# A change to a kernel

A Trainium2 kernel in raw Bass. Each change is traced through the code before it is run; then its result is given, and at the end why.

## The inputs

From the reference program:

~~~python
kernel_name = 'mk_xattn_ffn_d2_seqx_r8_cf6c20'
~~~

The reference program's inputs, by name, type and shape:

~~~text
x: float32 [2, 512, 128]
ctx_1024: float32 [2, 77, 128]
L0_xattn_Wqkv: float32 [384, 128]
L0_xattn_Wout: float32 [128, 128]
L0_xattn_b_out: float32 [128]
L0_xattn_Wgate: float32 [128, 128]
L0_xattn_b_gate: float32 [128]
L0_xattn_gamma: float32 [128]
L0_xattn_beta: float32 [128]
L0_ffn_Wg: float32 [128, 8]
L0_ffn_bg: float32 [8]
L0_ffn_W1: float32 [8, 128, 512]
L0_ffn_b1: float32 [8, 512]
L0_ffn_W2: float32 [8, 512, 128]
L0_ffn_b2: float32 [8, 128]
L1_xattn_W_Q: float32 [128, 128]
L1_xattn_b_Q: float32 [128]
L1_xattn_W_K: float32 [128, 128]
L1_xattn_b_K: float32 [128]
L1_xattn_W_V: float32 [128, 128]
L1_xattn_b_V: float32 [128]
L1_xattn_W_O: float32 [128, 128]
L1_xattn_b_O: float32 [128]
L1_ffn_router_w: float32 [8, 128]
L1_ffn_w1: float32 [8, 128, 512]
L1_ffn_w2: float32 [8, 512, 128]
~~~

## The kernel

This version passes the check below. Parts that the changes do not touch are left out, as marked.

~~~python
import numpy as np
import concourse.bass as bass
from concourse import mybir
from contextlib import ExitStack
B, T, D = 2, 512, 128
KV = 77
H, DH = 16, 8
P = 128
TILES = B * T // P
TB = T // P
KP = KV + 1
Q4 = 4
# ... lines 13 to 15 left out
ST = 3 * H // Q4 * DH
GT = 2
GROUPS = TILES // GT
GQ = GT * P
UG = H // Q4
UNITS = UG * GROUPS
AHEAD = 2
RING = 4
E, K2 = 8, 2
# ... lines 25 to 33 left out
ROW = D + 1
# ... lines 35 to 37 left out
GATE_DIV = float(np.float32(1.0) / np.float32(1.0 + 1e-6))
# ... lines 39 to 43 left out
C_IOTA = C_MASK + Q4
C_PAIR = C_IOTA + E
C_BROW = C_PAIR + TILES * K2
C_BCOL = C_BROW + TB * KP
C_END = C_BCOL + TB * P
# ... lines 49 to 51 left out
V_END = V_B1 + E * FC
W_FIRST = 5
W_NAMES = ["q0", "q0p", "k0", "k0p", "v0", "out0", "gate0", "q1", "k1", "v1", "o1"]
# ... lines 55 to 67 stand in the diff
              [(-1, "tokens", 0), (-1, "queries", 0), (-1, "tokens", 1), (-1, "tokens", 2), (-1, "queries", 1),
               (-1, "stack", 0), (-1, "tokens", 3), (-1, "queries", 2), (-1, "stack", 1), (0, "queries", 3),
               (1, "stack", 2), (2, "stack", 3)]]
# ... lines 71 to 76 left out
DVE_QUERIES = [[(-1, "rotated", 0), (-1, "keys", 0), (-1, "rotated", 1), (-1, "stack", 0), (-1, "rotated", 2),
                (-1, "bias", 0), (-1, "stack", 1), (0, "rotated", 3), (1, "stack", 2), (1, "stack", 3),
                (3, "keys", 1)],
               [(-1, "sum", 0), (-1, "sum", 1), (-1, "norm", 0), (-1, "sum", 2), (-1, "norm", 1),
                (-1, "sum", 3), (-1, "norm", 2), (-1, "norm", 3), (-1, "low", 0), (-1, "low", 1),
                (-1, "stack", 0), (-1, "low", 2), (-1, "stack", 1), (0, "low", 3), (1, "stack", 2),
                (2, "stack", 3)]]
WEIGHT_TURNS = [[6, 7, 8, 9], [3, 4, 5, 6]]
def at_turn(queries, turn):
    return [(name, g) for when, name, g in queries if when == turn]
def due(steps, u):
    for name, delay in steps.items():
        g, rest = divmod(u - delay - (UG - 1), UG)
# ... lines 90 to 92 left out
        elif rest == 0 and 0 <= g < GROUPS and not (g == GROUPS - 1 and name + "3" in steps):
            yield name, g
def bias_factors():
# ... lines 96 to 98 left out
    def weights(out):
        inv = BN / out
        at = (np.arange(out) + 0.5) * inv - 0.5
        w = np.maximum(0.0, 1.0 - np.abs(at[None, :] - np.arange(BN)[:, None]) / max(inv, 1.0))
# ... lines 103 to 105 left out
    for t in range(TB):
        first = min(max(t * P * BN // T - 1, 0), BN - NEAR)
        yield over_keys[first:first + NEAR], over_tokens[first:first + NEAR, t * P:(t + 1) * P]
def constants():
# ... lines 110 to 117 left out
    for t, (by_key, by_token) in enumerate(bias_factors()):
        for first in (0, LOW):
            c[first:first + NEAR, C_BROW + t * KP:C_BROW + t * KP + KV] = by_key
            c[first:first + NEAR, C_BCOL + t * P:C_BCOL + (t + 1) * P] = by_token
    part = np.arange(P)[:, None]
    own = np.where(part < ST, part // DH % Q4, part - ST)
    c[:, C_MASK:C_MASK + Q4] = own == np.arange(Q4)[None, :]
# ... lines 125 to 128 left out
def two_block_kernel(nc, x, ctx, consts, sq, cols, rows, wg, wr, w1b, w2b, w1d, w2d, out):
# ... lines 130 to 134 left out
    with ExitStack() as stack:
        def sb(name, shape, dt=F32):
            return stack.enter_context(nc.sbuf_tensor(name, shape, dt))
        def sem(name):
            return stack.enter_context(nc.semaphore(name))
# ... lines 140 to 145 left out
        router = sb("router", [P, 2, E])
# ... lines 147 to 150 left out
        ident = sb("ident", [P, P])
        tri = sb("tri", [P, P], BF16)
        ones = sb("ones", [P, P], BF16)
        power = sb("power", [P, TILES])
        hidk = sb("hidk", [P, TILES, K2, ROW])
        hidb = sb("hidb", [P, TILES, D])
        pairu = sb("pairu", [P, E, SC], U32)
        xres = sb("xres", [P, TILES, D])
        hid = sb("hid", [P, TILES, D])
        base = sb("base", [P, TILES, D])
# ... lines 161 to 166 left out
        rstd = sb("rstd", [P, TILES])
        inT = sb("inT", [P, B, T])
# ... lines 169 to 174 left out
        kT = sb("kT", [P, B, KP])
        ropek = sb("ropek", [P, B, KV])
        khi = sb("khi", [P, B, KP], F32R)
        klo = sb("klo", [P, B, KP], F32R)
        krep = sb("krep", [ST, UG, B * KP])
        qst = sb("qst", [P, UG, B * T], F32R)
        kst = sb("kst", [P, B, H, KP], F32R)
        vpad = sb("vpad", [KV, B, H, 32])
        onepad = sb("onepad", [KV, 4, 32])
        peak = sb("peak", [P, 2, GT, Q4])
        probT = sb("probT", [P, RING, Q4, GQ])
        bkey = sb("bkey", [P, TB, KP], F32R)
        btok = sb("btok", [P, TB, P], F32R)
        spare = sb("spare", [1, 4])
        one = sb("one", [1, P])
        attT = sb("attT", [P, B, T])
# ... lines 191 to 193 left out
        ytok = hidb
        gbias = sb("gbias", [P, E])
        logit = sb("logit", [P, TILES, E])
        top = sb("top", [P, TILES, 8])
        topi = sb("topi", [P, TILES, 8], U32)
# ... lines 199 to 204 stand in the diff
        over = sb("over", [P, TILES, K2])
        slotu = sb("slotu", [P, TILES, K2], U32)
        wdif = sb("wdif", [P, TILES])
# ... lines 208 to 222 left out
        ps = stack.enter_context(nc.psum_tensor("ps", [P, 8, 512], F32))
        BS, BK, BNUM, BDEN, BY, BR = 0, 2, 4, 5, 6, 7
        STACK_BANKS = [BS, BK, BY, BNUM]
        def tokens_bank(g):
            return (BR, BNUM)[g % 2]
# ... lines 228 to 249 left out
        s_rstd = sem("rstd_ready")
# ... lines 251 to 254 left out
        s_kvsb = sem("kv_in_sbuf")
# ... lines 256 to 265 left out
        s_qstA = sem("q_stack_half_ACT")
        s_qstD = sem("q_stack_half_DVE")
# ... lines 268 to 279 left out
        s_pv = [sem(f"attended{m}") for m in range(2)]
# ... lines 281 to 286 left out
        s_tanh = sem("gate_tanh")
        s_hbase = sem("residual_ready")
        s_hidk = [sem(f"moe_rows{m}") for m in range(2)]
# ... lines 290 to 295 stand in the diff
        s_dif = [sem(f"weight_difference{m}") for m in range(2)]
        s_wexp = [sem(f"weight_exp{m}") for m in range(2)]
        s_pick = [sem(f"picked{m}") for m in range(2)]
        s_rank = [sem(f"ranks{m}") for m in range(2)]
        s_slot = [sem(f"slots{m}") for m in range(2)]
# ... lines 301 to 333 left out
        def _(sp):
            xt = x.rearrange("b (t p) d -> p (b t) d", p=P)
            sp.dma_start(ctxs[:], ctx.rearrange("b k d -> k b d")).then_inc(s_ctx, 16)
            for b in range(B):
                sp.dma_start(xres[:, TB * b:TB * b + TB, :], xt[:, TB * b:TB * b + TB, :]).then_inc(s_x[b], 16)
# ... lines 339 to 341 left out
            sp.dma_start(row[:], rows.broadcast_to([P, R_END])).then_inc(s_rows, 16)
            sp.dma_start(router[:, 0, :], wg).then_inc(s_rows, 16)
            sp.dma_start(router[:, 1, :], wr).then_inc(s_rows, 16)
# ... lines 345 to 388 left out
            for g in range(GROUPS):
                sp.wait_ge(s_sum[1], GT * (g + 1))
                sp.dma_start(ot[:, GT * g:GT * g + GT, :], xres[:, GT * g:GT * g + GT, :]).then_inc(s_out, 16)
            sp.wait_ge(s_out, 16 * GROUPS)
        @block.gpsimd
        def _(pool):
            pool.memset(power[:], -0.5).then_inc(s_iset, 1)
            pool.memset(ident[:], 0.0).then_inc(s_iset, 1)
            pool.memset(tri[:], 1.0).then_inc(s_iset, 1)
            pool.memset(ones[:], 1.0).then_inc(s_iset, 1)
# ... lines 399 to 408 left out
            def link(ins):
                step[0] += 1
                ins.then_inc(s_pool, 1)
                pool.wait_ge(s_pool, step[0])
            count = [0]
            def deviations(var, parts=P):
# ... lines 415 to 417 left out
                pool.tensor_tensor(rstd[0:parts, var], vare[0:parts, var], power[0:parts, var],
                                   ALU.pow).then_inc(s_rstd, 1)
# ... lines 420 to 423 left out
            def send(m, g):
# ... lines 425 to 428 left out
                for t in range(GT * g, GT * g + GT):
                    for k in range(K2):
                        pool.indirect_dma_start(
                            sent[m], bass.IndirectOffsetOnAxis(ap=slotu[:, t, k:k + 1], axis=0),
                            hidk[:, t, k, :], None, bounds_check=NSLOT - 1, oob_is_err=False).then_inc(s_sent[m], 16)
            def residual(g):
                pool.wait_ge(s_hid[1], g + 1)
                pool.tensor_tensor(base[:, of_group(g), :], xres[:, of_group(g), :], hidk[:, of_group(g), 0, 0:D],
                                   ALU.add).then_inc(s_base, 1)
# ... lines 438 to 442 left out
            def route(m):
                for u in range(UNITS + max(POOL_STEPS[m].values())):
                    if u in WEIGHT_TURNS[m]:
                        low_weights(m, WEIGHT_TURNS[m].index(u))
                    for name, g in due(POOL_STEPS[m], u):
                        if name == "deviation":
                            deviations(of_group(g))
                        elif name == "residual":
                            if m == 1:
                                residual(g)
                        else:
                            send(m, g)
# ... lines 455 to 468 left out
            def rotary_sum(g):
                pool.wait_ge(s_rope, g + 1)
                q = q32[:, g % 2, :]
                pool.tensor_tensor(q, q, ropeb[:, g % 2, :], ALU.add).then_inc(s_qsum, 1)
# ... lines 473 to 481 left out
            pool.affine_select(out=tri[:], in_=tri[:], compare_op=ALU.is_gt, fill=0.0, base=0,
# ... lines 483 to 485 left out
            pool.wait_ge(s_set, 3)
            blocks = ident[:].rearrange("p (j c) -> p j c", j=UG)
            n = ST // 3
# ... lines 489 to 494 stand in the diff
                rotary_sum(g)
                low_queries(g)
            pool.wait_ge(s_rows, 64)
            pool.wait_ge(s_cst, 32)
            for b in range(B):
                s = of_batch(b)
                pool.tensor_tensor(base[:, s, :], xres[:, s, :], hid[:, s, :], ALU.add).then_inc(s_hbase, 1)
                pool.tensor_tensor(hidb[:, s, :], hid[:, s, :],
                                   row[:, R_BOUT:R_BOUT + D].unsqueeze(1).broadcast_to([P, TB, D]),
                                   ALU.subtract).then_inc(s_hbase, 1)
            pool.tensor_copy(hidk[:, :, :, D], cst[:, C_PAIR:C_PAIR + TILES * K2].rearrange("p (t k) -> p t k", k=K2))\
# ... lines 506 to 515 left out
        def _(act):
# ... lines 517 to 520 left out
            for b in range(B):
                own = cst[ST:ST + Q4, C_MASK:C_MASK + Q4].unsqueeze(1).unsqueeze(3).broadcast_to([Q4, UG, Q4, KP])
                act.activation(kst[ST:ST + Q4, b].rearrange("p (j q) k -> p j q k", j=UG), own, ACT.Identity)\
                   .then_inc(s_kones, 1)
            def high_weights(m, k):
                act.wait_ge(s_w1[k], 16 * (m + 1))
                act.copy(w1hi[:, PIECE * k:PIECE * k + PIECE, :], raw[:, k % RAWS]).then_inc(s_w1hi[m], 1)
            def load_table(func, n):
                act.activation(spare[0:1, n:n + 1], one[0:1, 0:1], func)
            def maxima(a, u):
                b, at, j = place(u)
                act.wait_ge(s_pkT[a], u + 1)
                act.copy(qst[ST:ST + Q4, j, at:at + GQ], ps[ST:ST + Q4, BK + u % 2, 0:GQ]).then_inc(s_pkTsb[a], 1)
            def attention(a, u):
# ... lines 535 to 537 left out
                if rest == UG - 1 and 0 <= g < GROUPS:
# ... lines 539 to 541 left out
                    act.copy(numden, ps[:, BNUM:BDEN + 1, 0:GQ]).then_inc(s_nd[a], 1)
# ... lines 543 to 550 left out
            def tanh(a, g):
# ... lines 552 to 554 left out
            def projected(a, g):
                act.wait_ge(s_yz, g + 1)
                act.activation(yT, ps[:, BY, 0:GQ], ACT.Identity, bias=col[:, V_BOUT:V_BOUT + 1]).then_inc(s_yT, 1)
            def copies(m, g):
                act.wait_ge(s_hid[m], g + 1)
                s = slice(GT * g, GT * g + GT)
                act.copy(hidk[:, s, 1, 0:D], hidk[:, s, 0, 0:D]).then_inc(s_hidk[m], 1)
            def turned(m, g):
                act.wait_ge(s_hTp[m], g + 1)
                b, at = divmod(g, GROUPS // B)
                act.copy(inT[:, b, GQ * at:GQ * at + GQ], ps[:, BR, 0:GQ]).then_inc(s_hTsb[m], 1)
# ... lines 566 to 580 left out
            def keys_out(a):
                act.wait_ge(s_krep, a + 1)
                rep = ps[0:ST, BNUM:BNUM + 2, :].rearrange("p i (j c) -> p (i j) c", j=2)
                act.copy(krep[:], rep[:, :, 0:B * KP]).then_inc(s_krepsb, 1)
            def attention_input(a, g):
                act.wait_ge(s_inTp, GROUPS * a + g + 1)
                b, at = divmod(g, GROUPS // B)
# ... lines 588 to 591 left out
                else:
                    act.copy(dst, ps[:, tokens_bank(g), 0:GQ]).then_inc(s_inT, 1)
            def high_queries(a, g):
                if g >= 2:
                    act.wait_ge(s_qrep, GROUPS * a + g - 1)
                if a == 0:
                    act.wait_ge(s_qsum, g + 1)
                    act.copy(qhi[:, g % 2, :], q32[:, g % 2, :]).then_inc(s_qhi, 1)
# ... lines 600 to 603 left out
            def stack_half(a, g):
                act.wait_ge(s_qrep, GROUPS * a + g + 1)
                act.copy(*stacked(g, 0)).then_inc(s_qstA, 1)
            def query_steps(a, turn):
                for name, g in at_turn(ACT_QUERIES[a], turn):
                    if name == "tokens":
                        attention_input(a, g)
                    elif name == "high":
                        high_queries(a, g)
                    elif name == "stack":
                        stack_half(a, g)
                    elif a == 0:
                        keys_out(0)
            for a in range(2):
                query_steps(a, -1)
                load_table(ACT.Exp, 2 + a)
                for u in range(UNITS + max(ACT_STEPS[a].values())):
# ... lines 621 to 624 left out
                    for name, g in due(ACT_STEPS[a], u):
                        steps[name](a, g)
                if a == 0:
                    keys_out(1)
                weights(a)
                load_table(ACT.Silu, a)
# ... lines 631 to 636 stand in the diff
                                for f in range(FC):
                                    act.wait_ge(s_oup, FC * n + f + 1)
                                    if f == 0 and n >= 1:
# ... lines 640 to 644 left out
        def _(dve):
            order = {s_dve: 0, s_oorder: 0}
            def link(ins, on=s_dve):
                order[on] += 1
                ins.then_inc(on, 1)
                dve.wait_ge(on, order[on])
            def variances(src, n, at, parts=P):
                for k in range(n):
                    last = dve.bn_stats(stats[0:parts, at + k, :], src[:, k, :])
                link(last)
                for k in range(n):
                    last = dve.bn_aggr(mv[0:parts, at + k, :], stats[0:parts, at + k, :])
                last.then_inc(s_var, 1)
            group = [0]
            def normed(dst, src, n, at, parts=P):
                group[0] += 1
                dve.wait_ge(s_rstd, group[0])
                for k in range(n):
                    last = dve.tensor_scalar(dst[:, k, :], src[:, k, :], mv[0:parts, at + k, 0:1],
                                             rstd[0:parts, at + k:at + k + 1], ALU.subtract, ALU.mult)
                return last
            def attention(a, u):
                if u < UNITS:
                    dve.wait_ge(s_sc[a], u + 1)
                    s = ps[:, BS:BS + 2, 0:Q4 * KP].rearrange("p i (q k) -> p i q k", q=Q4)[:, :, :, 0:KV]
# ... lines 670 to 672 left out
            def attended(a, g):
                dve.wait_ge(s_nd[a], g + 1)
                b, at = divmod(g, GROUPS // B)
                link(dve.reciprocal(rden, numden[:, 1]))
                dve.tensor_tensor(attT[:, b, GQ * at:GQ * at + GQ], numden[:, 0], rden, ALU.mult)\
                   .then_inc(s_att[a], 1)
            def projected(a, g):
# ... lines 680 to 683 left out
                dve.tensor_tensor(ytok[:, rows_of(g), :], ps[:, BY, GQ:2 * GQ].rearrange("p (t d) -> p t d", t=GT),
                                  hidb[:, rows_of(g), :], ALU.subtract).then_inc(s_yread, 1)
            def residual(a, g):
                s = rows_of(g)
                if a == 0:
                    dve.wait_ge(s_tanh, g + 1)
# ... lines 690 to 704 stand in the diff
                    dve.wait_ge(s_sent[0], 16 * NPAIR // P)
                normed(hidk[:, rows_of(g), 0, 0:D], xres[:, rows_of(g), :], GT, GT * g).then_inc(s_hid[m], 1)
# ... lines 707 to 719 stand in the diff
                for t in range(GT * g, GT * g + GT):
                    last = dve.max_index(topi[:, t, :], top[:, t, :], logit[:, t, :])
                order[s_dve] += 1
                last.then_inc(s_dve, 1)
                dve.tensor_tensor(wdif[:, s], top[:, s, 1], top[:, s, 0], ALU.subtract).then_inc(s_dif[m], 1)
                dve.wait_ge(s_dve, order[s_dve])
                link(dve.tensor_copy(topf[:, s, :], topi[:, s, 0:K2]))
                iota = cst[:, C_IOTA:C_IOTA + E].unsqueeze(1).unsqueeze(1).broadcast_to([P, GT, K2, E])
# ... lines 728 to 733 stand in the diff
                rp = ps[:, BR, P:P + GT * E].rearrange("p (t e) -> p t e", t=GT)
                link(dve.tensor_tensor(ranked[:, s], pick[:, s], rp.unsqueeze(2).broadcast_to([P, GT, K2, E]), ALU.mult))
                link(dve.tensor_reduce(rank[:, s, :], ranked[:, s], AX.X, ALU.add))
                dve.tensor_scalar(over[:, s, :], rank[:, s, :], float(CAP[m]), float(NSLOT), ALU.is_ge, ALU.mult)
                link(dve.scalar_tensor_tensor(out=slot[:, s, :], in0=topf[:, s, :], scalar=float(SLOT),
                                              in1=rank[:, s, :], op0=ALU.mult, op1=ALU.add))
                dve.tensor_tensor(slotu[:, s, :], slot[:, s, :], over[:, s, :], ALU.add).then_inc(s_slot[m], 1)
# ... lines 741 to 746 stand in the diff
                k = kT[:, :, 0:KV]
                if a == 0:
                    kr = ps[:, 2, 256:256 + B * KV].rearrange("p (b k) -> p b k", b=B)
                    cos = cst[:, C_COS:C_COS + KV].unsqueeze(1).broadcast_to([P, B, KV])
                    sin = cst[:, C_SIN:C_SIN + KV].unsqueeze(1).broadcast_to([P, B, KV])
                    link(dve.memset(kT[:, :, KV:KP], 0.0))
                    link(dve.scalar_tensor_tensor(out=k, in0=kp, scalar=SCALE, in1=cos, op0=ALU.mult, op1=ALU.mult))
                    link(dve.scalar_tensor_tensor(out=ropek[:], in0=kr, scalar=SCALE, in1=sin, op0=ALU.mult, op1=ALU.mult))
                    link(dve.tensor_tensor(k, k, ropek[:], ALU.add))
                else:
                    link(dve.tensor_scalar(k, kp, col[:, V_BK:V_BK + 1], SCALE, ALU.add, ALU.mult))
                link(dve.tensor_copy(khi[:], kT[:]))
# ... lines 759 to 761 left out
                for b in range(B):
                    v = ps[0:KV, 3, b * D:(b + 1) * D].rearrange("p (g j d) -> p g j d", g=4, j=4)
                    for j in range(4):
# ... lines 765 to 767 left out
                        else:
                            bv = row[0:KV, R_BV:R_BV + D].rearrange("p (g j d) -> p g j d", g=4, j=4)
                            last = dve.tensor_tensor(dst, v[:, :, j, :], bv[:, :, j, :], ALU.add)
                last.then_inc(s_kvfree, 1)
            def stack_keys(a, b):
                dve.wait_ge(s_krepsb, a + 1)
                own = cst[0:ST, C_MASK:C_MASK + Q4].unsqueeze(1).unsqueeze(3).broadcast_to([ST, UG, Q4, KP])
                dve.tensor_tensor(kst[0:ST, b].rearrange("p (j q) k -> p j q k", j=UG),
                                  krep[:, :, b * KP:(b + 1) * KP].unsqueeze(2).broadcast_to([ST, UG, Q4, KP]), own,
                                  ALU.mult).then_inc(s_kvsb, 1)
            def next_context(m, g):
                if g == GROUPS - 1:
                    dve.wait_ge(s_ctxT, 2)
                    dve.tensor_copy(kinT[:], ps[:, BS, 0:B * KV].rearrange("p (b k) -> p b k", b=B)).then_inc(s_kin, 1)
            def next_parts(m, g):
                if g == GROUPS - 1:
                    keys_and_values(1)
            def next_keys(m, g):
# ... lines 786 to 788 left out
            steps = dict(attended=attended, projected=projected, residual=residual, hidden=hidden,
                         choose=choose, slots=slots, next_context=next_context, next_parts=next_parts,
                         next_keys=next_keys)
            def queries(g):
                at = GQ * (g % (GROUPS // B))
# ... lines 794 to 797 left out
                dve.tensor_tensor(ropeb[:, g % 2, :], ps[:, queries_bank(g), GQ:2 * GQ], cst[:, C_SIN + at:C_SIN + at + GQ],
                                  ALU.mult).then_inc(s_rope, 1)
# ... lines 800 to 806 left out
            def stack_half(a, g):
                dve.wait_ge(s_qrep, GROUPS * a + g + 1)
                dve.tensor_copy(*stacked(g, 1)).then_inc(s_qstD, 1)
# ... lines 810 to 844 left out
            def combine(m, g):
# ... lines 846 to 854 left out
                for t in tiles:
                    dve.scalar_tensor_tensor(out=xres[:, t, :], in0=got[:, t, 1, :], scalar=wtok[:, t, 1:2],
                                             in1=norm[:, t, :], op0=ALU.mult, op1=ALU.add).then_inc(s_sum[m], 1)
# ... lines 858 to 861 left out
            def attention_norm(g):
                normed(norm[:, rows_of(g), :], xres[:, rows_of(g), :], GT, GT * g).then_inc(s_norm, 1)
            def bias_parts():
                dve.wait_ge(s_cstb, 16)
                by_key = cst[:, C_BROW:C_BROW + TB * KP].rearrange("p (t k) -> p t k", t=TB)
                dve.tensor_copy(btok[:], cst[:, C_BCOL:C_BCOL + TB * P].rearrange("p (t k) -> p t k", t=TB)).then_inc(s_bfac, 1)
# ... lines 868 to 874 left out
            for b in range(B):
                dve.wait_ge(s_x[b], 16)
                variances(xres[:, TB * b:TB * b + TB, :], TB, TB * b)
            for b in range(B):
                s = slice(TB * b, TB * b + TB)
                normed(hid[:, s, :], xres[:, s, :], TB, TB * b).then_inc(s_h, 1)
                dve.wait_ge(s_h, b + 1)
                variances(hid[:, s, :], TB, TB * b)
            dve.wait_ge(s_cst, 32)
            dve.wait_ge(s_ctxT, 1)
            dve.tensor_scalar(kinT[:], ps[:, 0, 0:B * KV].rearrange("p (b k) -> p b k", b=B),
                              col[:, V_GAMMA:V_GAMMA + 1], col[:, V_BETA:V_BETA + 1], ALU.mult, ALU.add)\
               .then_inc(s_kin, 1)
            for b in range(B):
                s = slice(TB * b, TB * b + TB)
                normed(norm[:, s, :], hid[:, s, :], TB, TB * b).then_inc(s_norm, 1)
                if b == 0:
                    keys_and_values(0)
            def query_steps(a, turn):
                for name, g in at_turn(DVE_QUERIES[a], turn):
                    if name == "sum":
                        before_attention(g)
                    elif name == "norm":
                        attention_norm(g)
                    elif name == "rotated":
                        queries(g)
                    elif name == "low":
                        low_queries(g)
                    elif name == "stack":
                        stack_half(a, g)
                    elif name == "keys":
                        stack_keys(0, g)
                    else:
                        bias_parts()
# ... lines 909 to 914 stand in the diff
                for name, g in due(DVE_STEPS[0], u):
                    steps[name](0, g)
            experts(0)
            with overflows(dve):
                link(dve.tensor_tensor(ranked[:], pick[:], over[:].unsqueeze(3).broadcast_to([P, TILES, K2, E]),
                                       ALU.mult), s_oorder)
                link(dve.tensor_tensor(ranked[:], ranked[:], wtok[:].unsqueeze(3).broadcast_to([P, TILES, K2, E]),
                                       ALU.mult), s_oorder)
                link(dve.tensor_tensor(wover[:], ranked[:, :, 0, :], ranked[:, :, 1, :], ALU.add), s_oorder)
                link(dve.tensor_scalar(wover[:], wover[:], 1.0 / NSLOT, None, ALU.mult), s_oorder)
                for e in range(E):
                    b2 = row[:, R_B2 + e * D:R_B2 + (e + 1) * D].unsqueeze(1).broadcast_to([P, TB, D])
                    for b in range(B):
                        dve.wait_ge(s_odown, B * e + b + 1)
                        y = ytok[:, 0:TB, :]
                        dve.tensor_tensor(y, ps[:, 4, :].rearrange("p (t d) -> p t d", t=TB), b2, ALU.add)\
                           .then_inc(s_osum, 1)
                        dve.wait_ge(s_osum, B * e + b + 1)
                        for k in range(TB):
                            t = TB * b + k
                            last = dve.scalar_tensor_tensor(out=xres[:, t, :], in0=y[:, k, :], scalar=wover[:, t, e:e + 1],
                                                            in1=xres[:, t, :], op0=ALU.mult, op1=ALU.add)
                        link(last, s_oorder)
            query_steps(1, -1)
            for u in range(UNITS + max(DVE_STEPS[1].values())):
                attention(1, u)
                query_steps(1, u)
                for name, g in due(DVE_STEPS[1], u):
# ... lines 943 to 947 left out
        def _(pe):
            def warm_up(n, bank=BR):
                for _ in range(n):
                    pe.matmul(ps[:, bank, 0:GQ], ident[:], blank[:, 0:2, 0:D], start=True, stop=True)
            def transposed(bank, src, n, parts=P):
                for k in range(n):
                    last = pe.matmul(ps[:, bank, k * parts:(k + 1) * parts], src(k), ident[0:parts, 0:parts],
                                     start=True, stop=True, is_transpose=True)
                return last
            def scores(a, u):
                b, at, j = place(u)
                if j == 0:
                    pe.wait_ge(s_qstA, GROUPS * a + u // UG + 1)
                    pe.wait_ge(s_qstD, GROUPS * a + u // UG + 1)
# ... lines 962 to 976 left out
            def shifted_scores(a, u):
                b, at, j = place(u)
                pe.wait_ge(s_pkTsb[a], u + 1)
                if u == 0:
                    pe.wait_ge(s_qstA, GROUPS * a + 2)
                    pe.wait_ge(s_qstD, GROUPS * a + 2)
# ... lines 983 to 986 left out
                for q in range(Q4):
# ... lines 988 to 990 left out
                    for i in range(GT if a == 0 else 0):
                        t = (at // P + i) % TB
                        o = GQ * (q % 2) + i * P
                        last = pe.matmul(ps[0:KP, BK + q // 2, o:o + P], bkey[0:LOW + NEAR, t, :],
                                         btok[0:LOW + NEAR, t, :], start=False, stop=(i == GT - 1))
                last.then_inc(s_st[a], 1)
            def attend(a, u):
                b, at, j = place(u)
                pe.wait_ge(s_exp[a], u + 1)
                if u == 0:
                    pe.wait_ge(s_qstA, GROUPS * (a + 1))
                    pe.wait_ge(s_qstD, GROUPS * (a + 1))
# ... lines 1003 to 1005 left out
                for bank in (BNUM, BDEN):
                    for q in range(Q4):
                        w = vpad[:, b, Q4 * q + j, :] if bank == BNUM else onepad[:, j, :]
# ... lines 1009 to 1011 left out
            def project(a, g):
# ... lines 1013 to 1015 left out
                b, at = divmod(g, GROUPS // B)
                q0 = GQ * at
                if a == 0:
                    pe.matmul(ps[:, BY, 0:GQ], weight("out0"), attT[:, b, q0:q0 + GQ], start=True, stop=True)
                for k in range(GT):
                    o = (GQ if a == 0 else 0) + k * D
                    last = pe.matmul(ps[:, BY, o:o + D], attT[:, b, q0 + k * P:q0 + (k + 1) * P],
                                     weight("out0" if a == 0 else "o1"), start=True, stop=True)
                last.then_inc(s_yz, 1)
            def gate(a, g):
                pe.wait_ge(s_yT, g + 1)
                pe.wait_ge(s_yread, g + 1)
                for k in range(GT):
                    z = ps[:, BY, k * D:(k + 1) * D]
                    pe.matmul(z, one[:], row[0:1, R_BGATE:R_BGATE + D], start=True, stop=False)
# ... lines 1031 to 1044 stand in the diff
                    last = pe.matmul(ps[:, BR, k * E:(k + 1) * E], inT[:, b, q0:q0 + P], router[:, m, :],
                                     start=True, stop=True)
# ... lines 1047 to 1061 stand in the diff
                names = (("k0", 0), ("k0p", 256)) if a == 0 else (("k1", 0),)
                for name, at in names:
                    pe.matmul(ps[:, 2, at:at + B * KV], weight(name), kinT[:].rearrange("p b k -> p (b k)"),
# ... lines 1065 to 1069 left out
            def stack_k(a):
                pe.wait_ge(s_ksplit, a + 1)
                n = ST // 3
                for j in range(UG):
                    for i, part in enumerate((khi, khi, klo)):
                        last = pe.matmul(ps[n * i:n * i + n, BNUM + j // 2, 256 * (j % 2):256 * (j % 2) + B * KP],
                                         ident[:, n * j:n * j + n], part[:].bitcast(F32).rearrange("p b k -> p (b k)"),
                                         start=True, stop=True)
                last.then_inc(s_krep, 1)
            def next_context(m, g):
                if g == GROUPS - 1:
                    pe.wait_ge(s_peak[0], UNITS)
                    transposed(BS, lambda k: ctxs[:, k, :], B, KV).then_inc(s_ctxT, 1)
            def next_parts(m, g):
# ... lines 1084 to 1086 left out
            def next_keys(m, g):
                if g == GROUPS - 1:
                    pe.wait_ge(s_nd[0], GROUPS)
                    stack_k(1)
            steps = dict(project=project, gate=gate, turn=turn, logits=logits, ranks=ranks, next_context=next_context,
                         next_parts=next_parts, next_keys=next_keys)
            def stack_q(a, g):
                pe.wait_ge(s_qlo, GROUPS * a + g + 1)
                if a == 0 and g == 1:
                    pe.wait_ge(s_kvfree, 1)
                for j in range(UG):
                    for i, part in enumerate((qhi, qlo)):
# ... lines 1099 to 1101 left out
            def tokens_in(a, g):
# ... lines 1103 to 1105 left out
                elif g == 1:
                    pe.wait_ge(s_krepsb, a + 1)
                transposed(tokens_bank(g), lambda k: norm[:, GT * g + k, :], GT).then_inc(s_inTp, 1)
            def project_q(a, g):
                b, at = divmod(g, GROUPS // B)
                q = inT[:, b, GQ * at:GQ * at + GQ]
# ... lines 1112 to 1118 left out
            def query_steps(a, turn):
                for name, g in at_turn(PE_QUERIES[a], turn):
                    if name == "tokens":
                        tokens_in(a, g)
                    elif name == "queries":
                        project_q(a, g)
                    elif name == "keys":
# ... lines 1126 to 1128 left out
            def attention(a):
                query_steps(a, -1)
                scores(a, 0)
                query_steps(a, 0)
                maxima(a, 0)
                scores(a, 1)
                query_steps(a, 1)
                for u in range(UNITS + max(PE_STEPS[a].values())):
                    if u < UNITS:
                        shifted_scores(a, u)
                    query_steps(a, u + 2)
                    if u + 1 < UNITS:
                        maxima(a, u + 1)
                    if u + 2 < UNITS:
                        scores(a, u + 2)
                    if AHEAD <= u < UNITS + AHEAD:
                        attend(a, u - AHEAD)
                    if u >= UNITS + AHEAD:
# ... lines 1147 to 1149 left out
            def experts(m):
# ... lines 1151 to 1157 left out
                def rows_in(e):
# ... lines 1159 to 1161 left out
                    for c in range(SC):
                        n = chunk_rows(EVEN[m], c)
                        last = pe.matmul(ps[:, e % 2, c * P:c * P + n], xe[0:n, e, c, 0:D], ident[0:n, 0:n],
                                         start=True, stop=True, is_transpose=True)
                    last.then_inc(s_xT[m], 1)
                def up(e):
                    pe.wait_ge(s_xTsb[m], e + 1)
                    for f in range(FC):
# ... lines 1170 to 1172 left out
                        parts = ((w1hi, xhi), (w1hi, xlo), (w1lo, xhi))
                        for i, (w, x) in enumerate(parts):
                            last = pe.matmul(ps[:, 2 + n % 4, 0:EVEN[m]], w[:, e, f * P:(f + 1) * P],
                                             x[:, e % 2, 0:EVEN[m]], start=(i == 0), stop=(i == len(parts) - 1))
# ... lines 1177 to 1201 left out
            pe.wait_ge(s_sq, 16)
            project_kv(0)
            pe.wait_ge(s_set, 11)
# ... lines 1205 to 1214 stand in the diff
                        for f in range(FC):
                            if n >= 1:
                                pe.wait_ge(s_osilu, FC * (n - 1) + f + 1)
                            for i, w in enumerate((w1hi, w1lo)):
                                last = pe.matmul(ps[:, f, :], w[:, e, f * P:(f + 1) * P].bitcast(F32), inT[:, b, :],
# ... lines 1220 to 1224 left out
                        for k in range(TB):
# ... lines 1226 to 1235 left out
def grouped(w):
    return w.reshape(-1, Q4, H // Q4, DH).transpose(0, 2, 1, 3).reshape(-1, D)
# ... lines 1238 to 1271 left out
~~~

## The check

Each version is built for the chip and then run in the instruction-level simulator with its race detector on. The run must end, and the outputs must be finite and agree with the reference within bounds. A version can fail by a data race, a semaphore race, a deadlock, NaN or inf, wrong values, a read of memory that it has not written, or a refusal by the build. The simulator fills memory that was never written with NaN and refuses most reads of bytes that still belong to an earlier tile.

## Change 1, to the kernel above

~~~diff
--- before.py
+++ after.py
@@ -55,13 +55,13 @@
 PE_STEPS = [dict(gate3=5, project=4, gate=7, turn=9, logits=10, ranks=11, next_context=8, next_parts=10,
                  next_keys=11, turn3=7, logits3=9, ranks3=10),
             dict(project=4, turn=7, logits=7, ranks=9)]
-DVE_STEPS = [dict(attended=5, projected3=6, residual3=7, hidden3=9, projected=8, residual=9, hidden=10,
-                  choose=12, slots=13, next_context=11, next_parts=13, next_keys=14, choose3=11, slots3=12),
-             dict(attended=5, residual=7, hidden=8, choose=10, slots=11)]
-ACT_STEPS = [dict(projected3=4, tanh3=5, projected=5, tanh=7, copies=8, turned=9),
-             dict(copies=9, turned=7)]
-POOL_STEPS = [dict(deviation=10, residual=12, send=15),
-              dict(deviation=5, residual=7, send=10)]
+DVE_STEPS = [dict(attended=5, projected3=6, residual3=7, projected=8, residual=9, choose=12, hidden=12, slots=13,
+                  next_context=11, next_parts=13, next_keys=14, choose3=11, hidden3=11, slots3=12),
+             dict(attended=5, residual=7, choose=10, hidden=10, slots=11)]
+ACT_STEPS = [dict(projected3=4, tanh3=5, projected=5, tanh=7, turned=9, copies=11),
+             dict(turned=7, copies=10)]
+POOL_STEPS = [dict(deviation=10, residual=13, send=15),
+              dict(deviation=5, residual=9, send=10)]
 PE_QUERIES = [[(-1, "tokens", 0), (-1, "queries", 0), (-1, "keys", 0), (-1, "tokens", 1), (-1, "tokens", 2),
                (-1, "queries", 1), (-1, "stack", 0), (-1, "queries", 2), (-1, "tokens", 3), (-1, "stack", 1),
                (0, "queries", 3), (1, "stack", 2), (2, "stack", 3)],
@@ -199,6 +199,8 @@
         topf = sb("topf", [P, TILES, K2])
         pick = sb("pick", [P, TILES, K2, E])
         picked = sb("picked", [P, TILES, E], BF16)
+        before = sb("before", [P, GROUPS, E], BF16)
+        centre = attT[:, 1, 0:P]
         ranked = sb("ranked", [P, TILES, K2, E])
         rank = sb("rank", [P, TILES, K2])
         slot = sb("slot", [P, TILES, K2])
@@ -290,6 +292,12 @@
         s_base = sem("base_ready")
         s_pair = [sem(f"pair_numbers{m}") for m in range(2)]
         s_hid = [sem(f"moe_input{m}") for m in range(2)]
+        s_xnew = [sem(f"residual_stream{m}") for m in range(2)]
+        s_centre = sem("centring_matrix")
+        s_rout = sem("routers_centred")
+        s_counts = [sem(f"counts_before{m}") for m in range(2)]
+        s_oturn = sem("overflow_input_T")
+        s_oturned = sem("overflow_input_T_sbuf")
         s_hTp = [sem(f"moe_input_T{m}") for m in range(2)]
         s_hTsb = [sem(f"moe_input_T_sbuf{m}") for m in range(2)]
         s_log = [sem(f"logits{m}") for m in range(2)]
@@ -489,6 +497,7 @@
             pool.tensor_copy(sel[:, 0, :, 0:n], blocks).then_inc(s_set, 1)
             pool.tensor_copy(sel[:, 1, :, n:2 * n], blocks).then_inc(s_set, 1)
             pool.tensor_copy(sel[:, 0, :, 2 * n:3 * n], blocks).then_inc(s_set, 1)
+            pool.tensor_scalar_add(centre, ident[:], -1.0 / D).then_inc(s_centre, 1)
             for b in range(B):
                 deviations(of_batch(b))
             for g in range(GROUPS):
@@ -631,6 +640,9 @@
                 experts(a)
                 if a == 0:
                     with overflows(act):
+                        for b in range(B):
+                            act.wait_ge(s_oturn, b + 1)
+                            act.copy(inT[:, b, :], ps[:, BR - b, :]).then_inc(s_oturned, 1)
                         for e in range(E):
                             for b in range(B):
                                 n = B * e + b
@@ -690,15 +702,16 @@
                     dve.wait_ge(s_yread, g + 1)
                     link(dve.scalar_tensor_tensor(out=ytok[:, s, :], in0=norm[:, s, :], scalar=1.0, in1=ytok[:, s, :],
                                                   op0=ALU.add, op1=ALU.mult))
-                    link(dve.scalar_tensor_tensor(out=xres[:, s, :], in0=ytok[:, s, :], scalar=0.5, in1=base[:, s, :],
-                                                  op0=ALU.mult, op1=ALU.add))
+                    dve.scalar_tensor_tensor(out=xres[:, s, :], in0=ytok[:, s, :], scalar=0.5, in1=base[:, s, :],
+                                             op0=ALU.mult, op1=ALU.add).then_inc(s_xnew[a], 1)
                 else:
                     dve.wait_ge(s_yz, GROUPS + g + 1)
                     bo = row[:, R_BO:R_BO + D].unsqueeze(1).broadcast_to([P, GT, D])
                     dve.tensor_tensor(ytok[:, s, :], ps[:, BY, 0:GQ].rearrange("p (t d) -> p t d", t=GT), bo, ALU.add)\
                        .then_inc(s_yread, 1)
                     dve.wait_ge(s_yread, GROUPS + g + 1)
-                    link(dve.tensor_tensor(xres[:, s, :], xres[:, s, :], ytok[:, s, :], ALU.add))
+                    dve.tensor_tensor(xres[:, s, :], xres[:, s, :], ytok[:, s, :], ALU.add).then_inc(s_xnew[a], 1)
+                dve.wait_ge(s_xnew[a], g + 1)
                 variances(xres[:, s, :], GT, GT * g)
             def hidden(m, g):
                 if m == 1 and g == 0:
@@ -707,13 +720,15 @@
             def choose(m, g):
                 s = rows_of(g)
                 dve.wait_ge(s_log[m], g + 1)
-                lp = ps[:, BR, 0:GT * E].rearrange("p (t e) -> p t e", t=GT)
-                if m == 0:
-                    bg = gbias[:].unsqueeze(1).broadcast_to([P, GT, E])
-                    link(dve.scalar_tensor_tensor(out=logit[:, s, :], in0=lp, scalar=GATE_DIV, in1=bg,
-                                                  op0=ALU.mult, op1=ALU.add))
-                else:
-                    link(dve.tensor_copy(logit[:, s, :], lp))
+                dve.wait_ge(s_rstd, group[0] + 1)
+                for t in range(GT * g, GT * g + GT):
+                    lp = ps[:, BR, t % GT * E:t % GT * E + E]
+                    if m == 0:
+                        last = dve.scalar_tensor_tensor(out=logit[:, t, :], in0=lp, scalar=rstd[:, t:t + 1], in1=gbias[:],
+                                                        op0=ALU.mult, op1=ALU.add)
+                    else:
+                        last = dve.tensor_scalar(logit[:, t, :], lp, rstd[:, t:t + 1], None, ALU.mult)
+                link(last)
                 for t in range(GT * g, GT * g + GT):
                     last = dve.max(top[:, t, :], logit[:, t, :])
                 link(last)
@@ -728,6 +743,16 @@
                 link(dve.tensor_tensor(pick[:, s], topf[:, s, :].unsqueeze(3).broadcast_to([P, GT, K2, E]), iota,
                                        ALU.is_equal))
                 dve.tensor_tensor(picked[:, s, :], pick[:, s, 0, :], pick[:, s, 1, :], ALU.add).then_inc(s_pick[m], 1)
+            def counts(m, g):
+                t = GT * g
+                dve.wait_ge(s_pick[m], g + 1)
+                if g < GROUPS - 1 and g == 0:
+                    dve.tensor_tensor(before[:, 1, :], picked[:, t, :], picked[:, t + 1, :], ALU.add)\
+                       .then_inc(s_counts[m], 1)
+                elif g < GROUPS - 1:
+                    link(dve.tensor_tensor(before[:, g + 1, :], before[:, g, :], picked[:, t, :], ALU.add))
+                    dve.tensor_tensor(before[:, g + 1, :], before[:, g + 1, :], picked[:, t + 1, :], ALU.add)\
+                       .then_inc(s_counts[m], 1)
             def slots(m, g):
                 s = rows_of(g)
                 dve.wait_ge(s_rank[m], g + 1)
@@ -741,6 +766,7 @@
                 if m == 0 and g == GROUPS - 1:
                     link(dve.tensor_reduce(most[:], ps[:, BR, 2 * P:2 * P + E], AX.X, ALU.max))
                     dve.tensor_copy(mostu[:], most[:]).then_inc(s_most, 1)
+                counts(m, g)
             def keys_and_values(a):
                 dve.wait_ge(s_kv, a + 1)
                 kp = ps[:, 2, 0:B * KV].rearrange("p (b k) -> p b k", b=B)
@@ -909,6 +935,9 @@
             query_steps(0, -1)
             dve.wait_ge(s_rows, 64)
             link(dve.tensor_scalar(gbias[:], row[:, R_BG:R_BG + E], GATE_DIV, None, ALU.mult))
+            dve.wait_ge(s_rout, 1)
+            dve.tensor_scalar(router[:, 0, :], ps[:, BS, Q4 * KP:Q4 * KP + E], GATE_DIV, None, ALU.mult)
+            dve.tensor_copy(router[:, 1, :], ps[:, BS, Q4 * KP + E:Q4 * KP + 2 * E]).then_inc(s_rout, 1)
             for u in range(UNITS + max(DVE_STEPS[0].values())):
                 attention(0, u)
                 query_steps(0, u)
@@ -1031,14 +1060,16 @@
                     last = pe.matmul(z, yT[:, k * P:(k + 1) * P], weight("gate0"), start=False, stop=True)
                 last.then_inc(s_z, 1)
             def turn(m, g):
-                pe.wait_ge(s_hid[m], g + 1)
+                pe.wait_ge(s_xnew[m], g + 1)
                 if g >= 1:
                     pe.wait_ge(s_slot[m], g)
                 if m == 1 and g == 0:
                     pe.wait_ge(s_inT, 2 * GROUPS)
-                transposed(BR, lambda k: hidk[:, GT * g + k, 0, 0:D], GT).then_inc(s_hTp[m], 1)
+                transposed(BR, lambda k: xres[:, GT * g + k, :], GT).then_inc(s_hTp[m], 1)
             def logits(m, g):
                 pe.wait_ge(s_hTsb[m], g + 1)
+                if m == 0 and g == 0:
+                    pe.wait_ge(s_rout, 2)
                 b, at = divmod(g, GROUPS // B)
                 for k in range(GT):
                     q0 = GQ * at + k * P
@@ -1047,15 +1078,19 @@
                 last.then_inc(s_log[m], 1)
             def ranks(m, g):
                 pe.wait_ge(s_pick[m], g + 1)
+                if g >= 1:
+                    pe.wait_ge(s_counts[m], g)
+                def summed(at, parts):
+                    for i, (by, chosen) in enumerate(parts):
+                        last = pe.matmul(ps[:, BR, at:at + E], by[:], chosen, start=(i == 0), stop=(i == len(parts) - 1))
+                    return last
+                t = GT * g
+                earlier = [(ones, before[:, g, :])] if g >= 1 else []
                 for k in range(GT):
-                    t = GT * g + k
-                    for s in range(t + 1):
-                        last = pe.matmul(ps[:, BR, P + k * E:P + (k + 1) * E], tri[:] if s == t else ones[:],
-                                         picked[:, s, :], start=(s == 0), stop=(s == t))
+                    last = summed(P + k * E, earlier + [(ones, picked[:, t + i, :]) for i in range(k)]
+                                  + [(tri, picked[:, t + k, :])])
                 if m == 0 and g == GROUPS - 1:
-                    for t in range(TILES):
-                        last = pe.matmul(ps[:, BR, 2 * P:2 * P + E], ones[:], picked[:, t, :],
-                                         start=(t == 0), stop=(t == TILES - 1))
+                    last = summed(2 * P, earlier + [(ones, picked[:, t + i, :]) for i in range(GT)])
                 last.then_inc(s_rank[m], 1)
             def project_kv(a):
                 pe.wait_ge(s_kin, a + 1)
@@ -1205,10 +1240,16 @@
             pe.wait_ge(s_kones, B)
             pe.wait_ge(s_iset, 8)
             pe.wait_ge(s_rows, 64)
+            pe.wait_ge(s_centre, 1)
+            pe.matmul(ps[:, BS, Q4 * KP:Q4 * KP + 2 * E], centre, router[:].rearrange("p m e -> p (m e)"),
+                      start=True, stop=True).then_inc(s_rout, 1)
             attention(0)
             experts(0)
             pe.wait_ge(s_ye[0], E)
             with overflows(pe):
+                for b in range(B):
+                    transposed(BR - b, lambda k: hidk[:, TB * b + k, 0, 0:D], TB).then_inc(s_oturn, 1)
+                pe.wait_ge(s_oturned, B)
                 for e in range(E):
                     for b in range(B):
                         n = B * e + b
~~~

### Trace

1. The hunks in order.
   - Step tables: `choose`/`hidden` share a delay; `copies` and `residual` move.
   - SBUF: new `before` [P, 4, 8] bf16; `centre` is a view of `attT[:, 1, 0:P]`.
   - Semaphores: `s_xnew`, `s_centre`, `s_rout`, `s_counts`, `s_oturn`, `s_oturned`.
   - Pool: writes `centre` from `ident`.
   - ACT overflow: copies banks BR-b (7, 6) to `inT`.
   - DVE `residual`: `link` becomes an `s_xnew` increment and wait.
   - DVE `choose`: scales logits by `rstd`.
   - DVE: new `counts`, called from `slots`.
   - DVE: rewrites `router` from bank BS, columns 312 to 327, after `query_steps(0, -1)`.
   - PE: `turn` transposes `xres`; `logits` waits `s_rout` 2; `ranks` uses `before`.
   - PE: a centring matmul into bank BS before `attention(0)`, and overflow transposes of `hidk`.

2. Step tables and `choose`. Does `choose` wait for the right deviation? `group[0]` is advanced only inside `normed`. In DVE_STEPS[0], `choose=12` is listed before `hidden=12`, so for g=0 `choose` waits `group[0] + 1` and the following `hidden` consumes the same group. For g=3, `choose3=11` precedes `hidden3=11`, at u = 15+11 = 26; g=2 ran at u = 11+12 = 23. Block 1 has `choose=10, hidden=10` in that order. The counts agree. The [P,1] operand `rstd[:, t:t+1]` is fp32 and legal beside a PSUM input.

3. `residual`. The removed `link` covered `xres` before `variances`. The replacement increments `s_xnew[a]` and waits `g + 1`: values 1, 2, 3, 4 in each block. The Trainium skill's VectorE page warns that same-engine read-after-write needs a semaphore; `dve.wait_ge(s_xnew[a], g + 1)` supplies it. PE `turn` waits on the same values before reading `xres`.

4. `counts` and `ranks`. Who writes `before` before it is read?
   - g=0: `ranks(0)` uses no `before`; `counts(0)` writes `before[:,1]` after `s_pick` 1.
   - g=1: `ranks(1)` waits `s_counts` 1 and reads `before[:,1]`; `counts(1)` links its first add into `before[:,2]`, then adds tile 3 in place.
   - g=3: waits `s_counts` 3 and reads `before[:,3]`, the sum of tiles 0 to 5. Local tiles 6 and 7 are added through `ones` or `tri`; the total at `2 * P` includes both.

   Counts up to 128 are exact in bf16. Closed by the `s_counts` waits.

5. `centre`. It is `ident` minus 1/128, symmetric, so `centre.T @ router` subtracts each router column's mean. Pool reads `ident` after `pool.wait_ge(s_set, 3)`. Does the later `attT` write destroy it too soon? The first write to `attT[:, 1]` is `attended` with g=2, in the unit loop, which DVE enters only after `dve.wait_ge(s_rout, 1)`, itself the matmul's completion. That alias is ordered.

6. The centring result in PSUM. PE writes `ps[:, BS, Q4 * KP:Q4 * KP + 2 * E]`: bank 0, columns 4*78 = 312 to 327, on 128 partitions, then enters `attention(0)`. The previous user, the context transpose into `ps[:, 0, 0:B * KV]`, was read before `s_kin` 1, for which `project_kv` waits. The matmul's start is safe.

7. Does the result survive until DVE reads it? PE runs `query_steps(0, -1)` at the head of `attention(0)`; PE_QUERIES[0] has `(-1, "stack", 0)` and `(-1, "stack", 1)`. `STACK_BANKS = [BS, BK, BY, BNUM]` gives group 0 bank BS. The wait `if a == 0 and g == 1: pe.wait_ge(s_kvfree, 1)` fits group 1 on banks 2 and 3, which hold keys and values.
   - Extent: `qst[0:ST]` is [96, UG=4, ...], so one group is 4 × 256 = 1024 columns, and ACT and DVE each take a half. A bank holds 512 fp32, so the group fills banks 0 and 1 completely. The exact matmul output lines are left out, but 1024 columns in a two-bank slot leave no gap.
   - Columns 312 to 327 therefore lie inside the second 256-column piece of bank 0, on partitions 0 to 95.

8. When does DVE read? `dve.tensor_scalar(router[:, 0, :], ps[:, BS, Q4 * KP:...])` stands after `query_steps(0, -1)`. DVE_QUERIES[0] at turn -1 includes `stack` 0 and 1, and `stack_half` does `dve.wait_ge(s_qrep, GROUPS * a + g + 1)`: DVE has waited `s_qrep` 1 and 2 before the router read. `s_qrep` 1 means that PE has stacked group 0 into banks 0 and 1. PE issued the centring matmul earlier, and the skill's TensorE page states that matmuls start and complete in program order. On every schedule, then, the order is: centring matmul, stack of group 0 over those columns, DVE read. `s_rout` 1 orders only the first against the third.
   - Consequence: 96 of the 128 rows of `router` become entries of the stacked queries, finite and unrelated to the router weights. Both router columns sets (gate and second block) are affected.

9. A second issue at the same place: `scores(0, 0)` writes columns 0 to 311 of bank 0 after `s_qstA` 1 and `s_qstD` 1. DVE signals the latter before its router read, and no printed line orders the read against those matmuls; only `logits` waits `s_rout` 2. The skill's PSUM page calls same bank and quadrant accesses by two engines a collision even at disjoint columns. The bytes do not overlap, so whether it is met depends on timing or on checking by bank.

10. Overflow. PE transposes `hidk` into banks 7 and 6 after `s_ye[0]`; ACT waits `s_oturn` b+1; PE waits `s_oturned` 2 before using `inT`. This restores normalised input, since `turn` now leaves raw `xres` there. The pairing is sound in the printed lines.

11. Weighing. The overwritten routers of steps 7 and 8 follow on every schedule: logits, chosen experts and weights would be computed from query values, finite but far from the reference. The bank overlap of step 9 is possible and could be reported earlier, but touches disjoint bytes. The forecast is wrong values, with a bank conflict as the main alternative.

Verdict before the run: it gives wrong values (chance of passing: 6 in 100).

### Result

The version failed with a data race.

~~~text
PsumBankConflict: PSUM bank conflict (core 0): DVE READ(ps) and the earlier PE WRITE(ps) both use PSUM bank 0, partitions 0-31, and nothing orders them: the earlier instruction is PE instruction #63 and engine DVE is only synchronized with PE instructions through #62.
Prior Instruction I-2393 :  PE Matmult wait:S[kv_in_sbuf]>=1 out=[dt.float32@ps_set:[[4096, 128], [1, 312]]] in=[dt.float32r@kst_set:[[2496, 96], [1, 312]], dt.float32r@qst_set:[[4096, 96], [1, 128]]] start_tensor_calc=True stop_tensor_calc=True tile_size=(128, 128) tile_position=(0, 0) 
Current Instruction I-1408 : DVE TensorScalarPtr wait:S[routers_centred]>=1 out=[dt.float32@router_set:[[16, 128], [1, 8]]] in=[dt.float32@ps_set+312:[[4096, 128], [1, 8]], 0.9999990463256836] op0=AluOpType.mult reverse0=False op1=AluOpType.bypass reverse1=False apply_transpose=False is_tensor_scalar_addr=False is_scalar_tensor_tensor=False is_tensor_tensor_scan=False negate_second_output=False 
~~~

## Trying a fix

Step 9 found the reported conflict: PE instruction #63 writes 312 columns of bank 0, while DVE, synchronized only through #62, reads at `ps_set+312`. Steps 7 and 8 found the earlier overwrite. DVE must read before its query steps, and PE must wait before `attention(0)`.

~~~diff
--- before.py
+++ after.py
@@ -933,5 +933,4 @@
                     else:
                         bias_parts()
-            query_steps(0, -1)
             dve.wait_ge(s_rows, 64)
             link(dve.tensor_scalar(gbias[:], row[:, R_BG:R_BG + E], GATE_DIV, None, ALU.mult))
@@ -939,4 +938,5 @@
             dve.tensor_scalar(router[:, 0, :], ps[:, BS, Q4 * KP:Q4 * KP + E], GATE_DIV, None, ALU.mult)
             dve.tensor_copy(router[:, 1, :], ps[:, BS, Q4 * KP + E:Q4 * KP + 2 * E]).then_inc(s_rout, 1)
+            query_steps(0, -1)
             for u in range(UNITS + max(DVE_STEPS[0].values())):
                 attention(0, u)
@@ -1244,4 +1244,5 @@
             pe.matmul(ps[:, BS, Q4 * KP:Q4 * KP + 2 * E], centre, router[:].rearrange("p m e -> p (m e)"),
                       start=True, stop=True).then_inc(s_rout, 1)
+            pe.wait_ge(s_rout, 2)
             attention(0)
             experts(0)
~~~

Both router reads now finish before PE can stack queries or write scores in bank 0. No cycle appears: DVE reaches the reads after `keys_and_values(0)`, whose PE inputs precede the centring matmul, and that matmul needs no DVE query step. The counts of `s_rout` stay 1 and 2. A left-out line could still hide a fault in the moved steps or the overflow path, but a pass is likelier. Chance of passing: 84 in 100.

The patched version passed the check.

The pass confirms the order around bank 0, though not on a chip; the two moves were not tested apart. The patch cures both the conflict and the overwrite. It gives up an overlap: PE's turn -1 steps wait for the router reads. PE's wait might stand just before group 0's stack, but only if no earlier step writes bank 0, and `queries_bank` is left out. That the centring matmul "needs no DVE query step" rests partly on left-out waits.

## Why change 1 failed

The deciding rule, in the message and in the Trainium skill's PSUM page, is that two engines need an order per bank and quadrant, even on disjoint columns. A wait on `s_rout` 1 orders DVE behind the centring matmul, but behind nothing that PE issues after it. A PE write meant to follow DVE's read must be ordered after that read by a chain of waits.

Before the change the routers came straight from their DMA, and no small result stood in bank 0 when attention began. DVE's earlier read there, into `kinT`, ended before `s_kin` 1, for which PE waits.

A chip would be harmed if the accesses overlap: the skill measures a collision error and wrong reads. Separately, group 0's stack likely overwrites the result before DVE reads it.

The trace in hindsight. Step 9 held the real pair but closed it wrongly: "whether it is met depends on timing or on checking by bank". The detector asks only whether a chain of waits orders the two, and the step itself had found none in the printed lines. The bank rule cited there makes that a failure in this check.

Step 11 then ranked wrong values first, though values are compared only after the run, and a race stops it earlier.

The overwriting in steps 7 and 8 is not refuted. It is likely, but was not run to its values.

To carry over. When a change parks a small result in unused columns of a PSUM bank, take its writer and each reader, list the other engines' accesses to that bank and quadrant, those meant to follow the last read included, and require a wait chain between each pair. A write ordered between the result's write and its last read must also miss the result's bytes. An unordered pair is a finding in itself, and is met before any comparison of values.
